# A change to a kernel

A Trainium2 kernel in Tile for eight cores. Each change is traced through the code before it is run; then its result is given, and at the end why.

## The inputs

From the reference program:

~~~python
kernel_name = 'mk_adj_preln_d1_adj_r2_5b83a6'
_drawn_inputs = setup_float32
def setup_float32(seed: int=0):
    np.random.seed(seed)
    _w = jnp.asarray
    def _rec_inputs():
        import jax
        import jax.numpy as jnp
        _gk = jax.random.key(0)
        x = 0.0001732 + 1 * jax.random.normal(jax.random.fold_in(_gk, 1), (5120, 64), jnp.float32)
        _a = jax.random.bernoulli(jax.random.fold_in(_gk, 2), 0.000390625, (5120, 5120))
        _af = _a.astype(jnp.float32)
        _af = _af * jax.random.uniform(jax.random.fold_in(_gk, 3), (5120, 5120), jnp.float32, 0.05, 0.02)
        adj = _af
        return (x, adj)
    x, adj = _rec_inputs()
    def _L0_gnn_setup():
        import jax, jax.numpy as jnp
        import numpy as np
        N_USERS = 2048
        N_ITEMS = 3072
        EMB = 64
        LN_EPS = 1e-05
        key = jax.random.key(0)
        ks = jax.random.split(key, 10)
        N = N_USERS + N_ITEMS
        ego = jax.random.normal(ks[0], (N, EMB), jnp.float32)
        adj = (jax.random.uniform(ks[1], (N, N), jnp.float32) < 0.01).astype(jnp.float32) * 0.02
        xav = float(np.sqrt(6.0 / (EMB + EMB)))
        W_u = jax.random.uniform(ks[2], (EMB, EMB), jnp.float32, -xav, xav)
        W_i = jax.random.uniform(ks[3], (EMB, EMB), jnp.float32, -xav, xav)
        diag_u = jax.random.uniform(ks[4], (N_USERS,), jnp.float32, 0.99, 1.01)
        diag_i = jax.random.uniform(ks[5], (N_ITEMS,), jnp.float32, 0.99, 1.01)
        par_u = jax.random.uniform(ks[6], (2,), jnp.float32, 0.0, 0.99)
        par_i = jax.random.uniform(ks[7], (2,), jnp.float32, 0.0, 0.99)
        ln_gamma = jnp.ones((EMB,), jnp.float32)
        ln_beta = jnp.zeros((EMB,), jnp.float32)
        return {'ego_embeddings': ego, 'adj': adj, 'W_u': W_u, 'diag_u': diag_u, 'par_u': par_u, 'W_i': W_i, 'diag_i': diag_i, 'par_i': par_i, 'ln_gamma': ln_gamma, 'ln_beta': ln_beta}
    _L0_gnn_all = _L0_gnn_setup()
    _L0_gnn_in = {k: v for k, v in _L0_gnn_all.items() if k in ('W_u', 'diag_u', 'par_u', 'W_i', 'diag_i', 'par_i', 'ln_gamma', 'ln_beta')}
    del _L0_gnn_all
    return {'x': x, 'adj': adj, 'L0_gnn_W_u': _L0_gnn_in['W_u'], 'L0_gnn_diag_u': _L0_gnn_in['diag_u'], 'L0_gnn_par_u': _L0_gnn_in['par_u'], 'L0_gnn_W_i': _L0_gnn_in['W_i'], 'L0_gnn_diag_i': _L0_gnn_in['diag_i'], 'L0_gnn_par_i': _L0_gnn_in['par_i'], 'L0_gnn_ln_gamma': _L0_gnn_in['ln_gamma'], 'L0_gnn_ln_beta': _L0_gnn_in['ln_beta']}
def setup_float32(seed=0):
    import zlib
    import numpy as np
    out = dict(_drawn_inputs(seed))
    spreads = {'L0_gnn_ln_gamma': (1.0, 0.2), 'L0_gnn_ln_beta': (0.0, 0.1)}
    factors = {'L0_gnn_diag_u': 8.0, 'L0_gnn_W_i': 4.257, 'L0_gnn_diag_i': 8.0}
    for name, (base, spread) in spreads.items():
        noise = np.random.default_rng([zlib.crc32(name.encode()), seed]).standard_normal(out[name].shape)
        drawn = base * np.exp(spread * noise) if base else spread * noise
        out[name] = jnp.asarray(drawn.astype(out[name].dtype))
    for name, factor in factors.items():
        out[name] = (out[name] * factor).astype(out[name].dtype)
    return out
def setup_inputs():
    return {k: jnp.asarray(v).astype(jnp.bfloat16) for k, v in setup_float32(0).items()}
~~~

## The kernel

This version passes the check below.

~~~python
from contextlib import ExitStack
import concourse.bass as bass
import concourse.tile as tile
from concourse import mybir
from concourse.masks import make_identity
F32 = mybir.dt.float32
BF = mybir.dt.bfloat16
ALU = mybir.AluOpType
ACTF = mybir.ActivationFunctionType
ET = mybir.EngineType
EPS = 1e-5
GROUP = [list(range(8))]
GCOLS = [(0, 384), (384, 256)]
def input_shard_spec():
    return {"adj": (None, ("core_a", "core_b", "hbm"))}
def kernel(tc, ins, outs):
    nc = tc.nc
    V, S, P, T = nc.vector, nc.scalar, nc.gpsimd, nc.tensor
    x, adj, out = ins["x"], ins["adj"], outs[0]
    def items(t):
        return t[2048:5120, :].rearrange("(p r m) f -> p r m f", p=128, r=8)
    def users(t):
        return t[0:2048, :].rearrange("(p r m) f -> p r m f", p=128, r=8)
    pid_s = nc.scalar.partition_id()
    pid_v = nc.vector.partition_id()
    stack = ExitStack()
    with tc.sbuf_pool(name="sb", bufs=1) as sp, tc.psum_pool(name="ps", bufs=1) as pp, \
            tc.manual_schedule(engines={ET.PE, ET.Activation, ET.DVE, ET.Pool, ET.SP}):
        E = sp.tile([128, 8, 320], BF, name="E")
        snd = [[sp.tile([128, 8, 128], BF, name=f"snd{g}{c}") for c in range(2 + g)] for g in range(2)]
        rcv = [[sp.tile([128, 8, 128], BF, name=f"rcv{g}{c}") for c in range(2 + g)] for g in range(2)]
        FI = sp.tile([128, 8, 192], BF, name="FI")
        FU = sp.tile([128, 8, 128], BF, name="FU")
        cc = stack.enter_context(tc.collective(
            replica_groups=GROUP, shared_outs=[E[:], *[t[:] for g in rcv for t in g], FI[:], FU[:]], sems=8))
        X6 = sp.tile([128, 6, 64], BF, name="X6")
        X = X6[:, 1:6, :]
        AI = [[sp.tile([128, 6, cw], BF, name=f"AI{g}{u}") for u in range(4)] for g, (c0, cw) in enumerate(GCOLS)]
        AU = [[sp.tile([128, 4, cw], BF, name=f"AU{g}{u}") for u in range(4)] for g, (c0, cw) in enumerate(GCOLS)]
        def load(t, view, m, g, u, split):
            c0, cw = GCOLS[g]
            for r in range(2 if split else 1):
                lo, hi = (r, r + 1) if split else (0, 2)
                nc.sync.dma_start(out=t[:, m * lo:m * hi, :],
                                  in_=view[:, 2 * u + lo:2 * u + hi, :, c0:c0 + cw].rearrange("p r m c -> p (r m) c"))
        def load_items(g, u):
            load(AI[g][u], items(adj), 3, g, u, (g, u) == (0, 3))
        def load_users(g, u):
            load(AU[g][u], users(adj), 2, g, u, (g, u) == (1, 3))
        load_users(0, 0)
        load_users(0, 1)
        rows4 = x[2047:5119, :].rearrange("(p r m) f -> p r (m f)", p=128, r=8)
        rows4 = bass.AP(tensor=rows4.tensor, offset=rows4.offset, ap=[*rows4.ap[:2], [1, 256]])
        S.dma_start(out=X6[:, 0:4, :], in_=rows4[:, bass.ds(pid_s, 1), :])
        S.dma_start(out=X[:, 3:5, :], in_=users(x).rearrange("p r m f -> p r (m f)")[:, bass.ds(pid_s, 1), :])
        W = sp.tile([64, 2, 64], BF, name="W")
        Ws = sp.tile([64, 2, 64], BF, name="Ws")
        par = sp.tile([1, 4], BF, name="par")
        one = sp.tile([1, 64], BF, name="one")
        par64 = sp.tile([64, 2, 2], F32, name="par64")
        aa = sp.tile([64, 2], F32, name="aa")
        DI = sp.tile([128, 8, 3], BF, name="DI")
        DU = sp.tile([128, 8, 2], BF, name="DU")
        gam = sp.tile([128, 64], BF, name="gam")
        bet = sp.tile([128, 64], BF, name="bet")
        gate = sp.tile([1, 1], BF, name="gate")
        epsb = sp.tile([128, 1], F32, name="epsb")
        warm = sp.tile([128, 1], F32, name="warm")
        nc.sync.dma_start(out=DI[:], in_=ins["L0_gnn_diag_i"][:].rearrange("(p r m) -> p r m", p=128, r=8))
        nc.sync.dma_start(out=DU[:], in_=ins["L0_gnn_diag_u"][:].rearrange("(p r m) -> p r m", p=128, r=8))
        load_items(0, 0)
        S.dma_start(out=W[:, 0, :], in_=ins["L0_gnn_W_i"][:, :])
        load_items(0, 1)
        load_users(0, 2)
        load_users(0, 3)
        zz = sp.tile([128, 512], BF, name="zz")
        V.memset(zz[:], 0.0)
        V.memset(epsb[:], EPS)
        V.memset(warm[:], 1.0)
        S.activation(warm[:], warm[:], ACTF.Abs_reciprocal_sqrt)
        ident = sp.tile([128, 128], BF, name="ident")
        make_identity(nc, ident[:])
        P.memset(one[:], 1.0)
        P.dma_start(out=par[:, 0:2], in_=ins["L0_gnn_par_i"][:].partition_broadcast(1))
        P.dma_start(out=par[:, 2:4], in_=ins["L0_gnn_par_u"][:].partition_broadcast(1))
        P.dma_start(out=W[:, 1, :], in_=ins["L0_gnn_W_u"][:, :])
        sel = sp.tile([128, 4, 4, 32], BF, name="sel")
        cen = sp.tile([128, 128], BF, name="cen")
        V.tensor_copy(cen[:], ident[:])
        for a in range(2):
            blk = cen[64 * a:64 * a + 64, 64 * a:64 * a + 64]
            V.tensor_scalar(blk, blk, -1.0 / 64, None, op0=ALU.add)
        cen2 = sp.tile([128, 64], BF, name="cen2")
        id2 = sp.tile([128, 64], BF, name="id2")
        V.tensor_tensor(id2[:], ident[:, 0:64], ident[:, 64:128], op=ALU.add)
        V.tensor_scalar(cen2[:], id2[:], -1.0 / 64, None, op0=ALU.add)
        def bank(tag, dt=F32, bufs=1):
            return pp.tile([128, 512 if dt == F32 else 1024], dt, name=tag, tag=tag, bufs=bufs)
        parp = bank("X2")
        T.matmul(parp[0:64, 0:4], lhsT=one[:], rhs=par[:], start=True, stop=True)
        S.copy(par64[:].rearrange("p a b -> p (a b)"), parp[0:64, 0:4])
        P.tensor_tensor(aa[:], par64[:, :, 0], par64[:, :, 1], op=ALU.mult)
        P.tensor_tensor(Ws[:], W[:], aa[:].unsqueeze(2).broadcast_to([64, 2, 64]), op=ALU.mult)
        DT = [sp.tile([128, cw // 64, 40, 64], BF, name=f"DT{g}") for g, (c0, cw) in enumerate(GCOLS)]
        TS = [sp.tile([128, 3 - g, 64], BF, name=f"TS{g}") for g in range(2)]
        TQ = [[sp.tile([128, 2, 64], BF, name=f"TQ{k}{b}") for b in range(2)] for k in range(5)]
        def tr(A, g, u, lo, hi):
            V.transpose(DT[g][:].bitcast(F32).rearrange("p b (r m) i -> p r m b i", m=5)[:, 2 * u:2 * u + 2, lo:hi],
                        A.bitcast(F32).rearrange("p (r m) (b j) -> p r m b j", r=2, j=32))
        def tr_items(g, u):
            tr(AI[g][u][:], g, u, 0, 3)
        def tr_users(g, u):
            tr(AU[g][u][:], g, u, 3, 5)
        def s1(g, u, kind, first=False, last=False):
            nblk = 3 - g
            t = XB[3][:, 256:384] if g else XB[3][:, 0:192]
            for r in range(2):
                for mi in range(3 if kind == "i" else 2):
                    m = mi if kind == "i" else 3 + mi
                    src = AI[g][u][:, 3 * r + mi, :] if kind == "i" else AU[g][u][:, 2 * r + mi, :]
                    for k in range(nblk):
                        T.matmul(t[:, 64 * k:64 * k + 64], lhsT=src[:, 128 * k:128 * k + 128], rhs=E[:, 2 * u + r, 64 * m:64 * m + 64],
                                 start=(first and r + mi + k == 0), stop=last, skip_group_check=True)
        def replicate_t(g, before=None):
            nblk = 3 - g
            t = XB[3][:, 256:384] if g else XB[3][:, 0:192]
            S.copy(TS[g][:].rearrange("p k f -> p (k f)"), t)
            if before:
                before()
            for k in range(nblk):
                q4 = [(HB[2 * k + b2] if g else XB[k])[:, 256 + 128 * b2:384 + 128 * b2] for b2 in range(2)]
                for b2 in range(2):
                    for s in range(2):
                        T.matmul(q4[b2][:, 64 * s:64 * s + 64], lhsT=sel[:, 2 * b2 + s, :, :].rearrange("p q j -> p (q j)"),
                                 rhs=TS[g][:, k, :], start=(g == 0), stop=True, skip_group_check=True)
                for b2 in range(2):
                    (V.tensor_copy if g * b2 else S.copy)(TQ[3 * g + k][b2][:].rearrange("p c f -> p (c f)"), q4[b2])
        def s2(g, B, col, slots, steps, start=False):
            single = slots == (2,)
            order = [(i, h) for i in range(len(steps)) for h in range(2)]
            if single:
                order.sort(key=lambda ih: (ih[0] + ih[1], ih[1]))
            for i, h in order:
                k, b2, s = steps[i]
                for q in range(4):
                    bb = h if single else b2
                    mv = DT[g][32 * q:32 * q + 32, 2 * k + bb].rearrange("p (d m) (i s) -> p s m d i", m=5, s=2)[:, s]
                    m0 = slots[0] if single else slots[0] + h
                    mv = mv[:, m0:m0 + 4:3] if len(slots) == 4 else mv[:, m0]
                    T.matmul(B[q][64 * h:64 * h + 64, col:col + (512 if len(slots) == 4 else 256)],
                             lhsT=TQ[3 * g + k][bb][32 * q:32 * q + 32, s, :], rhs=mv, start=(start and i == 0), stop=True,
                             skip_group_check=True)
        def steps(ks, b2s=(0, 1)):
            return [(k, b2, s) for k in ks for b2 in b2s for s in range(2)]
        def keep_warm(n, tag="X3", cols=512):
            wb = bank(tag)
            for _ in range(n):
                T.matmul(wb[:, 0:cols], lhsT=ident[:], rhs=zz[:, 0:cols], start=True, stop=True)
        st = sp.tile([128, 5, 6], F32, name="st")
        mv5 = sp.tile([128, 5, 2], F32, name="mv5")
        rs = sp.tile([128, 5], F32, name="rs")
        Dv = sp.tile([128, 5], F32, name="Dv")
        xr = sp.tile([128, 5, 64], BF, name="xr")
        dh = sp.tile([128, 5, 64], BF, name="dh")
        dhT = sp.tile([64, 5, 128], BF, name="dhT")
        e = sp.tile([128, 320], BF, name="e")
        tr_users(0, 0)
        for Dx, lo, hi in [(DI, 0, 3), (DU, 3, 5)]:
            V.tensor_copy(Dv[:, lo:hi], Dx[:, bass.ds(pid_v, 1), :].rearrange("p a m -> p (a m)"))
        for m in range(5):
            V.bn_stats(st[:, m, :], X[:, m, :])
        for m in range(5):
            V.bn_aggr(mv5[:, m, :], st[:, m, :])
        for m in range(5):
            V.tensor_scalar(xr[:, m, :], X[:, m, :], mv5[:, m, 0:1], 0.0, op0=ALU.subtract, op1=ALU.max)
        V.tensor_tensor(dh[:], xr[:], Dv[:].unsqueeze(2).broadcast_to([128, 5, 64]), op=ALU.mult)
        S.activation(rs[:], mv5[:, :, 1], ACTF.Abs_reciprocal_sqrt, bias=epsb[:, 0:1])
        keep_warm(16)
        tpe = bank("X1", BF)
        for m in range(5):
            T.transpose(tpe[0:64, 128 * m:128 * m + 128], dh[:, m, :], ident[:])
        V.tensor_copy(dhT[:, 0:3, :].rearrange("p a f -> p (a f)"), tpe[0:64, 0:384])
        S.copy(dhT[:, 3:5, :].rearrange("p a f -> p (a f)"), tpe[0:64, 384:640])
        ep = bank("X0")
        T.matmul(ep[:, 0:320], lhsT=ident[:], rhs=xr[:].rearrange("p a f -> p (a f)"), start=True, stop=False,
                 skip_group_check=True)
        for m in range(5):
            T.matmul(ep[:, 64 * m:64 * m + 64], lhsT=dhT[:, m, :], rhs=Ws[:, 0 if m < 3 else 1, :], start=False, stop=True,
                     skip_group_check=True)
        V.tensor_tensor(e[:].rearrange("p (m f) -> p m f", m=5), ep[:, 0:320].rearrange("p (m f) -> p m f", m=5),
                        rs[:].unsqueeze(2).broadcast_to([128, 5, 64]), op=ALU.mult)
        inc = cc.remote_dma_broadcast_einops(E[:], e[:], remote_sem=cc.sems[0], repeat="R p f -> S p R f")
        cc.wait_inc(cc.sems[0], inc, acquire=[E[:]])
        V.tensor_copy(AI[0][2][0:1, 0, 0:1], e[0:1, 0:1])
        load_items(0, 2)
        load_items(0, 3)
        for u in range(4):
            load_items(1, u)
            load_users(1, u)
        nc.sync.dma_start(out=gam[:], in_=ins["L0_gnn_ln_gamma"][:].partition_broadcast(128))
        nc.sync.dma_start(out=bet[:], in_=ins["L0_gnn_ln_beta"][:].partition_broadcast(128))
        for b2 in range(2):
            for s in range(2):
                src = ident[:, 64 * b2:64 * b2 + 64].rearrange("p (j s) -> p s j", s=2)[:, s, :]
                P.tensor_copy(sel[:, 2 * b2 + s, :, :], src.unsqueeze(1).broadcast_to([128, 4, 32]))
        base = sp.tile([128, 5, 64], F32, name="base")
        P.tensor_tensor(base[:], xr[:], rs[:].unsqueeze(2).broadcast_to([128, 5, 64]), op=ALU.mult)
        P.tensor_tensor(base[:], base[:], X, op=ALU.add)
        tr_users(0, 1)
        tr_items(0, 0)
        tr_items(0, 1)
        keep_warm(138, cols=44)
        HB = [bank(f"H{q}") for q in range(4)]
        XB = [bank(f"X{q}") for q in range(4)]
        def evacuate(g, c, B, col, engines):
            for q in range(4):
                engines[q % len(engines)](snd[g][c][:, :, 32 * q:32 * q + 32],
                                          B[q][:, col:col + 256].rearrange("p (d i) -> p d i", d=8))
        def exchange(g, c, k):
            return cc.remote_dma_broadcast_einops(rcv[g][c][:], snd[g][c][:], remote_sem=cc.sems[k],
                                                  rearrange="R p S f -> S p R f")
        def ship(c, B, col, k):
            evacuate(1, c, B, col, [V.tensor_copy, S.copy])
            cc.wait_inc(cc.sems[k], exchange(1, c, k), acquire=[rcv[1][c][:]])
        s1(0, 0, "u", first=True)
        s1(0, 1, "u")
        s1(0, 0, "i")
        s1(0, 1, "i")
        for u in range(2, 4):
            tr_users(0, u)
            s1(0, u, "u")
        for u in range(2, 4):
            tr_items(0, u)
            s1(0, u, "i", last=(u == 3))
        replicate_t(0)
        s2(0, HB, 0, (0, 1, 3, 4), steps([0, 1]) + steps([2], [0]), start=True)
        s2(0, HB, 256, (3, 4), steps([2], [1]))
        s2(0, XB, 0, (2,), steps([0, 1, 2], [0]), start=True)
        evacuate(0, 0, HB, 0, [S.copy])
        P.tensor_copy(gate[:], AI[1][3][0:1, 0, 0:1])
        cc.wait_inc(cc.sems[7], exchange(0, 0, 7), acquire=[rcv[0][0][:]])
        evacuate(0, 1, HB, 256, [S.copy])
        cc.wait_inc(cc.sems[1], exchange(0, 1, 1), acquire=[rcv[0][1][:]])
        P.tensor_tensor(base[:], base[:], bet[:].unsqueeze(1).broadcast_to([128, 5, 64]), op=ALU.add)
        for u in range(4):
            tr_items(1, u)
            s1(1, u, "i")
            tr_users(1, u)
            s1(1, u, "u", last=(u == 3))
        half = [sp.tile([128, 4 >> k, 128], BF, name=f"half{k}") for k in range(3)]
        def halve(k):
            src = half[k - 1] if k else rcv[0][0]
            V.tensor_tensor(half[k][:], src[:, 0:4 >> k, :], src[:, 4 >> k:8 >> k, :], op=ALU.add)
        replicate_t(1, lambda: s2(0, HB, 0, (0, 1), steps([2], [1]), start=True))
        halve(0)
        halve(1)
        s2(1, XB, 0, (2,), steps([0, 1], [0]))
        ship(2, XB, 0, 4)
        halve(2)
        s2(1, HB, 0, (0, 1), steps([0, 1]))
        ship(0, HB, 0, 2)
        s2(1, XB, 256, (3, 4), steps([0, 1]), start=True)
        ship(1, XB, 256, 3)
        fb = [bank(f"H{q}") for q in range(4)]
        F = [fb[0][:, 0:64], fb[1][:, 0:64], fb[3][:, 64:128], fb[2][:, 0:64], fb[3][:, 0:64]]
        def total(g, c, F=F):
            parts = [half[2][:, 0, :]] if (g, c) == (0, 0) else [rcv[g][c][:, r, :] for r in range(8)]
            for r, part in enumerate(parts):
                flags = dict(start=(r == 0 and (g == 0 or c == 2)), stop=(g * r == 7), skip_group_check=True)
                if c == 2:
                    T.matmul(F[2], lhsT=part, rhs=cen2[:], **flags)
                else:
                    for a in range(2):
                        T.matmul(F[3 * c + a], lhsT=part[64 * a:64 * a + 64, :], rhs=cen[64 * a:64 * a + 64, 64 * a:64 * a + 64], **flags)
        va = sp.tile([128, 5], F32, name="va")
        ra = sp.tile([128, 5], F32, name="ra")
        junk = sp.tile([128, 64], F32, name="junk")
        yn = sp.tile([128, 5, 64], F32, name="yn")
        Y = sp.tile([128, 5, 64], BF, name="Y")
        def send(m):
            dst, c, k = (FI, m, 5) if m < 3 else (FU, m - 3, 6)
            return cc.remote_dma_broadcast_einops(dst[:, :, 64 * c:64 * c + 64], Y[:, m, :], remote_sem=cc.sems[k],
                                                  repeat="R p f -> S p R f")
        def var(m):
            S.activation(junk[:], F[m], ACTF.Square, scale=0.125, accum_out=va[:, m:m + 1])
        def rstd(m, v):
            S.activation(ra[:, m:m + 1], v, ACTF.Abs_reciprocal_sqrt, bias=epsb[:, 0:1])
        def gain(m, F=F):
            V.tensor_tensor(yn[:, m, :], F[m], gam[:], op=ALU.mult)
        def finish(m):
            V.scalar_tensor_tensor(Y[:, m, :], yn[:, m, :], ra[:, m:m + 1], base[:, m, :], op0=ALU.mult, op1=ALU.add)
            return send(m)
        def finish_pair(m):
            bs = sp.tile([128, 6], F32, name="bs")
            bm = sp.tile([128, 2], F32, name="bm")
            V.bn_stats(bs[:], F[m + 1])
            var(m)
            rstd(m, va[:, m:m + 1])
            gain(m, F2)
            V.bn_aggr(bm[:], bs[:])
            gain(m + 1, F2)
            rstd(m + 1, bm[:, 1:2])
            return [finish(m), finish(m + 1)]
        total(1, 2)
        var(2)
        rstd(2, va[:, 2:3])
        gain(2)
        inc = [finish(2)]
        total(0, 0)
        total(1, 0)
        F2 = [bank(f"X{q}")[:, 0:64] for q in range(2)]
        total(0, 0, F2)
        total(1, 0, F2)
        inc += finish_pair(0)
        total(0, 1)
        total(1, 1)
        gain(4)
        for m in range(3, 5):
            var(m)
            rstd(m, va[:, m:m + 1])
        gain(3)
        inc += [finish(3), finish(4)]
        cc.wait_inc(cc.sems[5], sum(inc[:3]), acquire=[FI[:]])
        cc.wait_inc(cc.sems[6], sum(inc[3:]), acquire=[FU[:]])
        stack.close()
        nc.sync.dma_start(out=items(out), in_=FI[:].rearrange("p r (m f) -> p r m f", f=64))
        nc.scalar.dma_start(out=users(out), in_=FU[:].rearrange("p r (m f) -> p r m f", f=64))
~~~

## The check

Each version is built for the chip and then run in the instruction-level simulator with its race detector on. The run must end, and the outputs must be finite and agree with the reference within bounds. A version can fail by a data race, a semaphore race, a deadlock, NaN or inf, wrong values, a read of memory that it has not written, or a refusal by the build. The simulator fills memory that was never written with NaN and refuses most reads of bytes that still belong to an earlier tile. Tile gives a tile its slot at its first write; tiles of one tag take their slots in the order in which the code first writes them, while other ready work may be reordered; a deadlock over slots is found when the kernel is built.

## Change 1, to the kernel above

~~~diff
--- before.py
+++ after.py
@@ -39,14 +39,14 @@
         AU = [[sp.tile([128, 4, cw], BF, name=f"AU{g}{u}") for u in range(4)] for g, (c0, cw) in enumerate(GCOLS)]
         def load(t, view, m, g, u, split):
             c0, cw = GCOLS[g]
-            for r in range(2 if split else 1):
-                lo, hi = (r, r + 1) if split else (0, 2)
-                nc.sync.dma_start(out=t[:, m * lo:m * hi, :],
-                                  in_=view[:, 2 * u + lo:2 * u + hi, :, c0:c0 + cw].rearrange("p r m c -> p (r m) c"))
+            rows = view[:, 2 * u:2 * u + 2, :, c0:c0 + cw].rearrange("p r m c -> p (r m) c")
+            ends = [0, *split, 2 * m]
+            for lo, hi in zip(ends, ends[1:]):
+                nc.sync.dma_start(out=t[:, lo:hi, :], in_=rows[:, lo:hi, :])
         def load_items(g, u):
-            load(AI[g][u], items(adj), 3, g, u, (g, u) == (0, 3))
+            load(AI[g][u], items(adj), 3, g, u, (3,) if (g, u) == (0, 3) else ())
         def load_users(g, u):
-            load(AU[g][u], users(adj), 2, g, u, (g, u) == (1, 3))
+            load(AU[g][u], users(adj), 2, g, u, (2, 3) if (g, u) == (1, 3) else ())
         load_users(0, 0)
         load_users(0, 1)
         rows4 = x[2047:5119, :].rearrange("(p r m) f -> p r (m f)", p=128, r=8)
@@ -96,11 +96,6 @@
         V.tensor_scalar(cen2[:], id2[:], -1.0 / 64, None, op0=ALU.add)
         def bank(tag, dt=F32, bufs=1):
             return pp.tile([128, 512 if dt == F32 else 1024], dt, name=tag, tag=tag, bufs=bufs)
-        parp = bank("X2")
-        T.matmul(parp[0:64, 0:4], lhsT=one[:], rhs=par[:], start=True, stop=True)
-        S.copy(par64[:].rearrange("p a b -> p (a b)"), parp[0:64, 0:4])
-        P.tensor_tensor(aa[:], par64[:, :, 0], par64[:, :, 1], op=ALU.mult)
-        P.tensor_tensor(Ws[:], W[:], aa[:].unsqueeze(2).broadcast_to([64, 2, 64]), op=ALU.mult)
         DT = [sp.tile([128, cw // 64, 40, 64], BF, name=f"DT{g}") for g, (c0, cw) in enumerate(GCOLS)]
         TS = [sp.tile([128, 3 - g, 64], BF, name=f"TS{g}") for g in range(2)]
         TQ = [[sp.tile([128, 2, 64], BF, name=f"TQ{k}{b}") for b in range(2)] for k in range(5)]
@@ -111,22 +106,29 @@
             tr(AI[g][u][:], g, u, 0, 3)
         def tr_users(g, u):
             tr(AU[g][u][:], g, u, 3, 5)
-        def s1(g, u, kind, first=False, last=False):
+        def s1(g, u, kind, first=False, last=False, rest=0):
             nblk = 3 - g
             t = XB[3][:, 256:384] if g else XB[3][:, 0:192]
             for r in range(2):
                 for mi in range(3 if kind == "i" else 2):
                     m = mi if kind == "i" else 3 + mi
+                    if rest and (r, mi) == (1, 1):
+                        continue
                     src = AI[g][u][:, 3 * r + mi, :] if kind == "i" else AU[g][u][:, 2 * r + mi, :]
                     for k in range(nblk):
                         T.matmul(t[:, 64 * k:64 * k + 64], lhsT=src[:, 128 * k:128 * k + 128], rhs=E[:, 2 * u + r, 64 * m:64 * m + 64],
                                  start=(first and r + mi + k == 0), stop=last, skip_group_check=True)
-        def replicate_t(g, before=None):
+        def replicate_t(g):
             nblk = 3 - g
             t = XB[3][:, 256:384] if g else XB[3][:, 0:192]
             S.copy(TS[g][:].rearrange("p k f -> p (k f)"), t)
-            if before:
-                before()
+            for k in range(nblk if g else 0):
+                for b2 in range(2):
+                    for s in range(2):
+                        c = 128 * k + 64 * b2 + s
+                        T.matmul(HB[2 * k + b2][:, 256 + 128 * b2 + 64 * s:320 + 128 * b2 + 64 * s],
+                                 lhsT=AU[1][3][:, 3, c:c + 63:2].unsqueeze(1).broadcast_to([128, 4, 32]),
+                                 rhs=E[:, 7, 256:320], start=(s == 0), stop=False, skip_group_check=True)
             for k in range(nblk):
                 q4 = [(HB[2 * k + b2] if g else XB[k])[:, 256 + 128 * b2:384 + 128 * b2] for b2 in range(2)]
                 for b2 in range(2):
@@ -176,6 +178,11 @@
         V.tensor_tensor(dh[:], xr[:], Dv[:].unsqueeze(2).broadcast_to([128, 5, 64]), op=ALU.mult)
         S.activation(rs[:], mv5[:, :, 1], ACTF.Abs_reciprocal_sqrt, bias=epsb[:, 0:1])
         keep_warm(16)
+        parp = bank("X2")
+        T.matmul(parp[0:64, 0:4], lhsT=one[:], rhs=par[:], start=True, stop=True)
+        S.copy(par64[:].rearrange("p a b -> p (a b)"), parp[0:64, 0:4])
+        P.tensor_tensor(aa[:], par64[:, :, 0], par64[:, :, 1], op=ALU.mult)
+        P.tensor_tensor(Ws[:], W[:], aa[:].unsqueeze(2).broadcast_to([64, 2, 64]), op=ALU.mult)
         tpe = bank("X1", BF)
         for m in range(5):
             T.transpose(tpe[0:64, 128 * m:128 * m + 128], dh[:, m, :], ident[:])
@@ -233,9 +240,8 @@
             tr_items(0, u)
             s1(0, u, "i", last=(u == 3))
         replicate_t(0)
-        s2(0, HB, 0, (0, 1, 3, 4), steps([0, 1]) + steps([2], [0]), start=True)
-        s2(0, HB, 256, (3, 4), steps([2], [1]))
-        s2(0, XB, 0, (2,), steps([0, 1, 2], [0]), start=True)
+        s2(0, HB, 0, (0, 1, 3, 4), steps([0, 1, 2]), start=True)
+        s2(0, XB, 0, (2,), steps([0, 1], [0]), start=True)
         evacuate(0, 0, HB, 0, [S.copy])
         P.tensor_copy(gate[:], AI[1][3][0:1, 0, 0:1])
         cc.wait_inc(cc.sems[7], exchange(0, 0, 7), acquire=[rcv[0][0][:]])
@@ -246,12 +252,13 @@
             tr_items(1, u)
             s1(1, u, "i")
             tr_users(1, u)
-            s1(1, u, "u", last=(u == 3))
+            s1(1, u, "u", last=(u == 3), rest=(u == 3))
         half = [sp.tile([128, 4 >> k, 128], BF, name=f"half{k}") for k in range(3)]
         def halve(k):
             src = half[k - 1] if k else rcv[0][0]
             V.tensor_tensor(half[k][:], src[:, 0:4 >> k, :], src[:, 4 >> k:8 >> k, :], op=ALU.add)
-        replicate_t(1, lambda: s2(0, HB, 0, (0, 1), steps([2], [1]), start=True))
+        replicate_t(1)
+        s2(0, XB, 0, (2,), steps([2], [0]))
         halve(0)
         halve(1)
         s2(1, XB, 0, (2,), steps([0, 1], [0]))
~~~

### Trace

1. The diff, hunk by hunk.
 - `load`: a tuple of cut points replaces the boolean. It touches the `AI`/`AU` tiles and the SP DMA shapes.
 - The `parp` block moves from setup to after `keep_warm(16)`. It touches tag X2, `par64`, `aa` and `Ws`.
 - `s1` gains `rest`, which skips the (r, mi) == (1, 1) block.
 - `replicate_t` loses `before`. For g=1 it gains eight matmuls into `HB[0..3]` columns 256:512, with `start=(s == 0)`.
 - The g=0 `s2` calls: all steps now go to HB columns 0:512, and the single-slot call keeps only k=0,1.
 - `s1(1, 3, "u")` gets `rest=True`. After `replicate_t(1)`, `s2(0, XB, 0, (2,), steps([2], [0]))` replaces the old callback.

2. Loads. For items (0,3), m=3 and `ends` is [0, 3, 6]: two DMAs of three rows, the same pieces as before. For users (1,3), m=2 and `ends` is [0, 2, 3, 4]: rows 0:2, 2:3 and 3:4. Every other call gives [0, 2m], which is one DMA. `rows` merges r and m. In `"(p r m) f"` the r step is m rows and the m step is one row, so the merge is a single stride, and `t[:, lo:hi, :]` has the same [128, n, cw] shape. All four rows of `AU[1][3]` are written exactly once.

3. `parp` move. Does any reader of `Ws` come before its new writer? The only reader is the `ep` matmul with `rhs=Ws[:, 0 if m < 3 else 1, :]`, and it follows. Tag X2 is first written by `parp`, then by `XB[2]`; `keep_warm` uses X3, `tpe` X1 and `ep` X0. The chain is PE `parp`, ACT `S.copy(par64...)`, Pool `aa`, Pool `Ws`, then PE `ep`. ACT reaches the copy after `rs`, which needs only DVE statistics and `epsb`; the statistics come from `X`, `epsb` from a DVE memset, and neither needs anything from PE. Pool has issued `par` and `W[:, 1]` before this point, and its `sel` copies come later. No instruction in the chain waits for a later one on its own queue, so there is no cycle.

4. Which term does `rest` drop? With u=3, r=1, mi=1 and kind "u", m is 4, the source is `AU[1][3][:, 3, :]`, and the moving operand is `E[:, 7, 256:320]`. The added matmul uses `AU[1][3][:, 3, c:c + 63:2]` and `E[:, 7, 256:320]`, so it is the same block. The skip is confined to this call because the other calls leave `rest=0`.

5. Is it placed correctly? The old route puts T[128k + n, f] into `TS`. `sel[:, 2*b2+s]` is `ident` columns 64·b2 + 2j + s, repeated over q, so output partition (q, j) receives T[128k + 64·b2 + 2j + s]. The new stationary operand starts at c = 128k + 64·b2 + s with step 2. First trip: c=0, columns 0, 2, ..., 62, which is 32 values. Last trip: k=1, b2=1, s=1 gives c=193, columns 193 to 255, with slice end 256 equal to the tile's width. Broadcasting over 4 gives 128 output partitions in the same (q, j) order. The output columns 256+128·b2+64·s through +64 equal `q4[b2][:, 64*s:64*s+64]`. The sum is therefore the complete T.

6. Written bits in HB. The trips (k, b2) = (0,0), (0,1), (1,0), (1,1) hit banks HB[0], HB[1], HB[2], HB[3], each once with s=0 and start true. The Trainium skill's PSUM page says a first-matmul flag clears the bits of the whole 2 KiB bank on the quadrants written, here all four. The s=1 matmul goes to 64 columns whose bits are clear and overwrites. The `sel` matmuls use `start=(g == 0)`, false here, and meet set bits, so they add. That gives rest plus replicated `TS`.

7. Columns 0:256 of HB still hold the old g=0 sums. Does `s2(1, HB, 0, (0, 1), steps([0, 1]))` add to them, now that the callback's start is gone? The clear in step 6 covers 0:256 in every bank and nothing writes those columns between. The i=0 matmul therefore overwrites and later steps add. Group 1 is not mixed with shipped data.

8. Are the g=0 sums read before that overwrite? `evacuate(0, 0, HB, 0, ...)` and `evacuate(0, 1, HB, 256, ...)` are traced before the new matmuls. The new writes depend on those ACT reads of the same tiles, with same-bank accesses between engines serialised by Tile. Those ACT copies wait for PE work already issued. This closes without a cycle.

9. Completeness of g=0. The 4-slot call covers k=0,1,2 with both b2 and s: h=0 takes slots 0 and 3, h=1 slots 1 and 4, over 2·8·32 = 512 columns. Slots 0,1 go whole into `snd[0][0]` and 3,4 into `snd[0][1]`. Previously k=2, b2=1 of slots 0,1 travelled in the group 1 shipment; it is now in the first, and `total(0, 0)` plus `total(1, 0)` contain it once.

10. Slot 2. The first call starts XB[q] columns 0:256 on both 64-partition halves and adds k=0,1. The moved call adds k=2 with start false. Between them PE writes only `XB[3][:, 256:384]` with start false and the HB banks, so the bits stay set. `TQ[2]` is still intact because group 1 writes `TQ[3]` and `TQ[4]`; `DT[0]` is likewise not rewritten. `s2(1, XB, 0, (2,), ...)` follows, and only then does `ship(2, XB, 0, 4)` read. The start=True at column 256 comes after that shipment.

11. `s1(1, ...)` never sets `first`. Its columns 256:384 of XB[3] rely on a clear: the s2 start at XB still covers bank 3 and both halves before `s1(1, 0, "i")`. `TS[0]` was copied out of columns 0:192 before. After `replicate_t(1)` the moved s2 writes XB[3] while ACT has read `TS[1]` from that bank; the tracked dependency orders the two.

12. Operand legality. Stationary [128, 4, 32] has steps 0 and 2 in the free dimensions, bf16, in SBUF; 128 columns by K=128, moving [128, 64], fp32 output in one bank. The stationary operand is otherwise passed merged as `"p (q j)"`; here it stays three-dimensional because a zero step cannot merge. The SBUF page describes later dims as element steps with counts, a form that holds these numbers. How the builder's own shape test treats a 3-D stationary operand is not printed. Magnitudes barely move: one block skips a bf16 rounding.

13. PSUM conflicts in `replicate_t(1)`: the TQ copies alternate ACT on HB[2k] and DVE on HB[2k+1], different banks, while PE goes on to HB[2], HB[3]. The later `s2(1, HB)` waits for TQ through its operands.

14. Weighing. No fault was found. The riskiest new access is the eight-matmul block in HB, which must both supply the missing term and clear the banks for group 1; `start=(s == 0)` over each of the four banks closes it. The residual doubt is the builder's treatment of the zero-step 3-D stationary operand. The forecast is that the version passes.

Verdict before the run: it passes the check (chance of passing: 85 in 100).

### Result

The version was refused by the build.

~~~text
AssertionError: matmul: the stationary operand (lhsT) lowers to [[1024, 128], [0, 4], [2, 32]], which must be a [K, M] pattern with exactly one free dimension (got 3 dims including the partition dim); slice or rearrange lhsT so its free dims merge (the compiler back end: "RHS AP can only have one free dimension")
~~~

## Trying a fix

The build refuses the stationary operand of the new matmul in `replicate_t(1)`. In `[[1024, 128], [0, 4], [2, 32]]`, 1024 is the row of `AU[1][3]` (4 times 256), `[0, 4]` comes from `.unsqueeze(1).broadcast_to([128, 4, 32])`, and `[2, 32]` from `c:c + 63:2`. Steps 0 and 2 cannot merge, while `lhsT` may have one free dimension; step 12 of the trace left this open. The `lhsT=AU[1][3]` line set it off. A repair must still put the 32 columns on all four groups of output partitions and clear every quadrant of the four HB banks. Four matmuls with the plain step-2 slice, each to partitions `32 * q:32 * q + 32`, do both without a staging tile or copy. Every other printed stationary operand has one free dimension.

~~~diff
--- before.py
+++ after.py
@@ -127,7 +127,8 @@
                     for s in range(2):
                         c = 128 * k + 64 * b2 + s
-                        T.matmul(HB[2 * k + b2][:, 256 + 128 * b2 + 64 * s:320 + 128 * b2 + 64 * s],
-                                 lhsT=AU[1][3][:, 3, c:c + 63:2].unsqueeze(1).broadcast_to([128, 4, 32]),
-                                 rhs=E[:, 7, 256:320], start=(s == 0), stop=False, skip_group_check=True)
+                        for q in range(4):
+                            T.matmul(HB[2 * k + b2][32 * q:32 * q + 32, 256 + 128 * b2 + 64 * s:320 + 128 * b2 + 64 * s],
+                                     lhsT=AU[1][3][:, 3, c:c + 63:2],
+                                     rhs=E[:, 7, 256:320], start=(s == 0), stop=False, skip_group_check=True)
             for k in range(nblk):
                 q4 = [(HB[2 * k + b2] if g else XB[k])[:, 256 + 128 * b2:384 + 128 * b2] for b2 in range(2)]
~~~

Each `lhsT` is now `[[1024, 128], [2, 32]]`, one free dimension. Output partition 32q + j gets column c + 2j, as `sel` lays it out. For s=0 each q clears only its own quadrant, for s=1 the columns are clear, and the four together cover the bank, so `s2(1, HB, ...)` still overwrites old sums. New risks are the 32-column tile starting at partition 96 and a second fault hidden behind the refusal; both look small. Chance of passing: 84 in 100.

The patched version passed the check.

The run confirms that the build accepts the plain slice and that values and races pass with it; the patched version was not run on a chip. The patch cures the fault for the check. It keeps the change's direct route around `TS`, adds no ordering between engines, and gives up compactness: eight matmuls become 32. The other place to mend was a materialised tile, filled as `sel` is. The passing run tested all hunks together and proves none alone.

## Why change 1 failed

The rule is the builder's: without `perf_mode=DoubleRow`, a matmul's stationary operand must keep exactly one free dimension after merging. Two free dims merge only when the outer step equals the inner step times the inner count, here 2·32 = 64, which a zero step never gives. Before the change this block reached HB only through `TS` and the `sel` matmul, whose fourfold repeat was already written to memory and flattened with `rearrange`.

On a chip. The build refuses this version, so no program exists and nothing reaches a chip.

The trace in hindsight. Step 12 went wrong in how it weighed the operand. It wrote down the steps 0 and 2, noted that the shape "stays three-dimensional because a zero step cannot merge", and still leaned on the SBUF page's general account of later dims as steps and counts. That account covers operands at large, and the builder's rule for a stationary operand is narrower.

The printed code gave a warning. `P.tensor_copy(sel[:, 2 * b2 + s, :, :], src.unsqueeze(1).broadcast_to([128, 4, 32]))` copies the same kind of fourfold broadcast into memory before PE loads it, and every other stationary operand in the kernel has one free dim. Step 12 saw that the other stationary operands are merged and left the question open; step 14 named it as residual doubt and still forecast a pass.

Steps 5, 6 and 7 hold: the patched version keeps their columns and clears the same banks, one quadrant at a time.

To carry over. When a change hands a matmul a new stationary operand, write out its lowered step and count pairs and require one free dimension after merging; a zero-step broadcast in front of a strided slice does not merge.
